# A change to a kernel

A Trainium2 kernel in raw Bass. Each change is traced through the code before it is run; then its result is given, and at the end why.

## The inputs

From the reference program:

~~~python
kernel_name = 'mk_adj_preln_d1_adj_r2_b2a7dd'
_drawn_inputs = setup_inputs
def setup_inputs(seed: int=0):
    np.random.seed(seed)
    _w = jnp.asarray
    def _rec_inputs():
        import jax
        import jax.numpy as jnp
        _gk = jax.random.key(seed)
        x = 7.22e-05 + 1 * jax.random.normal(jax.random.fold_in(_gk, 1), (4096, 512), jnp.float32)
        _a = jax.random.bernoulli(jax.random.fold_in(_gk, 2), 0.00195312, (4096, 4096))
        _a = jnp.logical_or(_a, jnp.swapaxes(_a, -1, -2))
        _a = jnp.logical_or(_a, jnp.eye(4096, dtype=bool))
        _af = _a.astype(jnp.float32)
        adj = _af
        return (x, adj)
    x, adj = _rec_inputs()
    def _L0_gnn_setup():
        import jax, jax.numpy as jnp
        import numpy as np
        N = 4096
        D = 512
        key = jax.random.key(seed)
        ks = jax.random.split(key, 13)
        w_scale = 1.0 / np.sqrt(D)
        inp = {'query': jax.random.normal(ks[0], (N, D), dtype=jnp.float32), 'key': jax.random.normal(ks[1], (N, D), dtype=jnp.float32), 'value': jax.random.normal(ks[2], (N, D), dtype=jnp.float32), 'adj_matrix': jax.random.randint(ks[3], (N, N), 0, 2).astype(jnp.float32), 'Wq': jax.random.normal(ks[4], (D, D), dtype=jnp.float32) * w_scale, 'bq': jax.random.normal(ks[5], (D,), dtype=jnp.float32) * 0.01, 'Wk': jax.random.normal(ks[6], (D, D), dtype=jnp.float32) * w_scale, 'bk': jax.random.normal(ks[7], (D,), dtype=jnp.float32) * 0.01, 'Wv': jax.random.normal(ks[8], (D, D), dtype=jnp.float32) * w_scale, 'bv': jax.random.normal(ks[9], (D,), dtype=jnp.float32) * 0.01, 'Wm': jax.random.normal(ks[10], (D, D), dtype=jnp.float32) * w_scale, 'bm': jax.random.normal(ks[11], (D,), dtype=jnp.float32) * 0.01}
        return inp
    _L0_gnn_all = _L0_gnn_setup()
    _L0_gnn_in = {k: v for k, v in _L0_gnn_all.items() if k in ('key', 'value', 'Wq', 'bq', 'Wk', 'bk', 'Wv', 'bv', 'Wm', 'bm')}
    del _L0_gnn_all
    return {'x': x, 'adj': adj, 'L0_gnn_key': _L0_gnn_in['key'], 'L0_gnn_value': _L0_gnn_in['value'], 'L0_gnn_Wq': _L0_gnn_in['Wq'], 'L0_gnn_bq': _L0_gnn_in['bq'], 'L0_gnn_Wk': _L0_gnn_in['Wk'], 'L0_gnn_bk': _L0_gnn_in['bk'], 'L0_gnn_Wv': _L0_gnn_in['Wv'], 'L0_gnn_bv': _L0_gnn_in['bv'], 'L0_gnn_Wm': _L0_gnn_in['Wm'], 'L0_gnn_bm': _L0_gnn_in['bm']}
def setup_inputs(seed=0):
    import zlib
    import numpy as np
    out = dict(_drawn_inputs(seed))
    spreads = {}
    factors = {'L0_gnn_bq': 64.0, 'L0_gnn_bk': 64.0, 'L0_gnn_bv': 6.089, 'L0_gnn_bm': 5.69}
    for name, (base, spread) in spreads.items():
        noise = np.random.default_rng([zlib.crc32(name.encode()), seed]).standard_normal(out[name].shape)
        drawn = base * np.exp(spread * noise) if base else spread * noise
        out[name] = jnp.asarray(drawn.astype(out[name].dtype))
    for name, factor in factors.items():
        out[name] = (out[name] * factor).astype(out[name].dtype)
    return out
~~~

## The kernel

This version passes the check below. Parts that the changes do not touch are left out, as marked.

~~~python
import concourse.bass as bass
from concourse import mybir
from contextlib import ExitStack
def adjacency_attention(nc, x, adj, key, value, Wq, bq, Wk, bk, Wv, bv, Wm, bm, out):
    fp32 = mybir.dt.float32
    fp16 = mybir.dt.float16
    bf16 = mybir.dt.bfloat16
    i32 = mybir.dt.int32
    ALU = mybir.AluOpType
    ACT = mybir.ActivationFunctionType
    X = mybir.AxisListType.X
    ABSMAX = bass.bass_isa.ReduceOp.absmax
    P = 128
    N, D = x.shape
    M = key.shape[0]
    ND = D // P
    CW = 512
    CM = CW // P
    NC = M // CW
    NB = N // P
    STEPS = NB * NC
    PASS = 2 * NC
    NPASS = STEPS // PASS
    LAG_T = 9
    LAG_V = 10
    NPAIR = NC // 2
    ADJ_SLOTS = 4
    EPS = 1e-5
    ROOT = float(N) ** 0.5
    TOP = 8192.0
    PSCALE = 16384.0
    EXPONENT = 0x7F800000
    assert ROOT == 64.0 and NC == 8 and N % (2 * P) == 0 and M % CW == 0 and D == 4 * P
    ctx = ExitStack()
    with ctx:
        def sb(name, shape, dt=fp32):
            return ctx.enter_context(nc.sbuf_tensor(name, shape, dt))
        def sem(name):
            return ctx.enter_context(nc.semaphore(name))
        Kbuf = sb("Kbuf", [P, NC * 2048])
        Vbuf = sb("Vbuf", [P, M // P * D])
        Zbuf = sb("Zbuf", [P, 2, NC * CW])
        adjb = sb("adjb", [P, ADJ_SLOTS, CW])
        A_sb = sb("A_sb", [P, 2, ND, D], fp16)
        B_sb = sb("B_sb", [P, 2, ND, D], fp16)
        xq = sb("xq", [P, D])
        ho = sb("ho", [P, 2, ND, P], fp16)
        osb = sb("osb", [P, D])
        xr = sb("xr", [P, D])
        qT = sb("qT", [P, 2, 2, ND, P], fp16)
        pT = sb("pT", [P, 2, 2, CM, P], fp16)
        drop = sb("drop", [P, CW])
        qbias = sb("qbias", [P, D])
        obias = sb("obias", [P, D])
        ident = sb("ident", [P, P])
        bqc = sb("bqc", [P, ND])
        bkc = sb("bkc", [P, ND])
        bvc = sb("bvc", [P, ND])
        wcol = sb("wcol", [P, ND + 1])
        wpair = sb("wpair", [P, ND, 2], fp16)
        ksum = sb("ksum", [P, NC])
# ... lines 62 to 73 left out
        rs = sb("rs", [P, 2, 4])
        unit = sb("unit", [P, 2])
        cmx = sb("cmx", [P, 2, NC])
        smx = sb("smx", [P, 2, 3])
        psums = sb("psums", [P, 2, NPAIR])
        rsum = sb("rsum", [P, 2])
        def bank(name):
            return ctx.enter_context(nc.psum_tensor(name, [P, 512], fp32))
        S = [bank("S0"), bank("S1")]
        T = [bank("T0"), bank("T1")]
        O = [bank("O0"), bank("O1")]
        M0, M1 = bank("M0"), bank("M1")
        z0, z1 = Zbuf[:, 0, :], Zbuf[:, 1, :]
        def weight(z, at):
            return z[:, at:at + ND * D].rearrange("p (k d) -> p k d", k=ND)
        Wq_sb, Wk_sb = weight(z0, 0), weight(z0, ND * D)
        Wv_sb = weight(z1, 0)
        Wm_sb = weight(B_sb[:, :, :, :].rearrange("p a k d -> p (a k d)").bitcast(fp32), 0)
        WmT = weight(z0, ND * D)
        bqrep = pT[:, :, :, :, :].rearrange("p a b m n -> p (a b m n)").bitcast(fp32)[:, 0:ND * P]\
            .rearrange("p (k n) -> p k n", k=ND)
        bvrep = osb[:, :].rearrange("p (k n) -> p k n", k=ND)
        START = [T[0], T[1], O[0], O[1]]
        FILLS = ["A"] * ND + ["Wm^T"] * ND + ["B"] * (ND - 1) + [0] * ND + ["B"] + [1] * ND + ["bias"]
        FIRST_KEYS = 2
        for g in range(FIRST_KEYS, NC):
            FILLS += [g] * ND
        ASIDE = {2 * ND + ND - 1 + ND: S[0], FILLS.index("bias"): S[1]}
        def bank_of(n):
            return ASIDE[n] if n in ASIDE else START[sum(k not in ASIDE for k in range(n)) % len(START)]
        def last_in_bank(n):
            return max((k for k in range(n) if bank_of(k) is bank_of(n)), default=None)
        def read_by_act(n):
            return FILLS[n] == "Wm^T"
        def reads(n, by_act):
            return sum(read_by_act(k) == by_act for k in range(n + 1))
        def last_fill(what):
            return max(n for n, f in enumerate(FILLS) if f == what)
        ACT_SQUARES = [4, 5, 6, 6]
        V_SQUARES = [1, 2, 3, 4, 5, 6, 8, 10]
        V_TILES = [0] * 8 + [4 * n for n in range(9)]
        V_FIRST = V_TILES.count(0) - 1
        HS = 512.0
        def k_stage(g):
            at = Kbuf[:, (g + 1) * 2048:(g + 2) * 2048] if g < NC - 1 else z1[:, 2048:4096]
            return at.rearrange("p (j d) -> p j d", j=CM)
        def k_pair(g, half, s):
            at = (g * 2 + half) * ND * CW + s * CW
            return Kbuf[:, :].bitcast(fp16)[:, at:at + CW]
        V_PARTS = [(g * CM, CM) for g in range(NC - 1)] + [(M // P - 4, 2), (M // P - 2, 1), (M // P - 1, 1)]
        def v_stage(j, n=1):
            if j >= M // P - 2:
                return (xr, osb)[j - (M // P - 2)][:, :]
            return Vbuf[:, (j + 2) * D:(j + 2 + n) * D]
        def v_pair(j, half):
            at = (2 * j + half) * D
            return Vbuf[:, :].bitcast(fp16)[:, at:at + D]
        def blk(ap, s):
            return ap[:, s * P:(s + 1) * P]
        w_in = [sem(f"w_in{k}") for k in range(ND)]
        m_in, wv_in, bm_in = sem("m_in"), sem("wv_in"), sem("bm_in")
        b_in = sem("b_in")
        k_in = [sem(f"k_in{g}") for g in range(NC)]
        v_in = [sem(f"v_in{g}") for g in range(len(V_PARTS))]
        x_in = sem("x_in")
        x2_in = sem("x2_in")
        adj_in = [sem(f"adj_in{s}") for s in range(ADJ_SLOTS)]
        stored = sem("stored")
        ident_ready = sem("ident_ready")
# ... lines 143 to 185 left out
        q_ready = sem("q_ready")
        scores_done = sem("scores_done")
        z1_ready = sem("z1_ready")
        abs_ready = sem("abs_ready")
        drop_ready = sem("drop_ready")
        cmax_ready = sem("cmax_ready")
        rowmax_ready = sem("rowmax_ready")
        smax_ready = sem("smax_ready")
        exp_done = sem("exp_done")
        pT_done = sem("pT_done")
        p_hi = sem("p_hi")
        p_lo = sem("p_lo")
        pv_done = sem("pv_done")
        rsum_ready = sem("rsum_ready")
        osb_ready = sem("osb_ready")
        oTp_done = sem("oTp_done")
        oT_ready = sem("oT_ready")
        outp_done = sem("outp_done")
        xr_ready = sem("xr_ready")
        res_ready = sem("res_ready")
        Q_SMALL = 10
        def wait(eng, s, v):
            if not (isinstance(v, int) and v <= 0):
                eng.wait_ge(s, v)
        class Step:
            def __init__(self, i, j):
                self.t, self.j, self.c, self.p = PASS * i + j, j, j % NC, (j // NC) % 2
                self.b = 2 * i + j // NC
                fixed = isinstance(i, int)
                t, b = (self.t, self.b) if fixed else (PASS + j, 2 + j // NC)
                late = fixed and i > 0
                self.has_scores = not late or t < STEPS
                self.has_max = t >= 1 and (not late or t - 1 < STEPS)
                self.has_T = t >= LAG_T and (not late or t - LAG_T < STEPS)
                self.has_V = t >= LAG_V and (not late or t - LAG_V < STEPS)
                self.has_prep = not late or b + 1 < NB
                self.has_exp = b >= 1 and (not late or b - 1 < NB)
                self.has_out = b >= 2 and (not late or b - 2 < NB)
                self.more_adj = not late or t + ADJ_SLOTS < STEPS
                self.more_x = not late or b + 2 < NB
                self.pair = NPAIR * 2 * i + (j - LAG_T) // 2
                self.adj_n = (PASS // ADJ_SLOTS) * i + j // ADJ_SLOTS
        def by_pool(j):
            return j % 4 == 3 and j > 3
        def in_pairs(eng, j):
            n = sum(by_pool(k) == by_pool(j) for k in range(j + 1))
            eng.wait_ge(v_ready2 if by_pool(j) else v_ready, n)
        LAST = LAG_V + 5
        FIRST = 2
        def run(engine, step):
            for i in range(FIRST):
                for j in range(PASS):
                    step(Step(i, j))
            with engine.Fori(FIRST, NPASS - 1) as i:
                for j in range(PASS):
                    step(Step(i, j))
            for j in range(PASS):
                step(Step(NPASS - 1, j))
            for j in range(LAST):
                step(Step(NPASS, j))
        block = ctx.enter_context(nc.Block())
        @block.sync
        def _(sp):
            def load_adj(b, c, slot):
                sp.dma_start(adjb[:, slot, :], adj[bass.ds(b * P, P), c * CW:(c + 1) * CW])\
                    .then_inc(adj_in[slot], 16)
            kv = key.rearrange("(g j p) d -> g p j d", p=P, j=CM)
            vv = value.rearrange("(j p) d -> p j d", p=P)
            wqv, wkv = [w.rearrange("(p k) d -> p k d", k=ND) for w in (Wq, Wk)]
            for k in range(ND):
                sp.dma_start(Wq_sb[:, k, :], wqv[:, k, :]).then_inc(w_in[k], 16)
                sp.dma_start(Wk_sb[:, k, :], wkv[:, k, :]).then_inc(w_in[k], 16)
            sp.dma_start(xq[:, :], x[0:P, :]).then_inc(x_in, 16)
            sp.dma_start(Wm_sb, Wm.rearrange("(k p) d -> p k d", p=P)).then_inc(m_in, 16)
            sp.dma_start(Wv_sb, Wv.rearrange("(p k) d -> p k d", k=ND)).then_inc(wv_in, 16)
            for g in range(NC):
                sp.dma_start(k_stage(g), kv[g, :, :, :]).then_inc(k_in[g], 16)
            for t in range(ADJ_SLOTS):
                load_adj(0, t, t)
            for g, (j, m) in enumerate(V_PARTS):
                if g == 4:
                    sp.wait_ge(qTp_done, 1)
                    sp.dma_start(xq[:, :], x[P:2 * P, :]).then_inc(x_in, 16)
                if g == len(V_PARTS) - 1:
                    sp.wait_ge(start_mm, last_fill("bias") + 1)
                sp.dma_start(v_stage(j, m).rearrange("p (j d) -> p j d", j=m), vv[:, j:j + m, :])\
                    .then_inc(v_in[g], 16)
            def step(s):
                if s.has_scores and s.more_adj:
                    wait(sp, z1_ready, s.t + 1)
                    load_adj(s.b + (s.c + ADJ_SLOTS) // NC, (s.c + ADJ_SLOTS) % NC, s.j % ADJ_SLOTS)
                if s.c == 0 and s.has_out:
                    o = s.b - 2
                    wait(sp, stored, 16 * o)
                    sp.dma_start(xr[:, :], x[bass.ds(o * P, P), :]).then_inc(x2_in, 16)
                if s.c == 6 and s.more_x:
                    wait(sp, qTp_done, s.b + 2)
                    sp.dma_start(xq[:, :], x[bass.ds((s.b + 2) * P, P), :]).then_inc(x_in, 16)
                if s.c == 7 and s.has_out:
                    o = s.b - 2
                    wait(sp, res_ready, o + 1)
                    sp.dma_start(out[bass.ds(o * P, P), :], xr[:, :]).then_inc(stored, 16)
            run(sp, step)
            sp.wait_ge(res_ready, NB)
            sp.dma_start(out[(NB - 1) * P:NB * P, :], xr[:, :]).then_inc(stored, 16)
            sp.wait_ge(stored, 16 * NB)
        @block.gpsimd
        def _(pool):
            pool.memset(mhalf[:, :], -0.5)
            pool.memset(half[:, :], 0.5)
            pool.memset(hscale[:, :], HS)
            pool.memset(eps[:, :], EPS)
            pool.memset(ident[:, :], 0.0).then_inc(ident_ready, 1)
            pool.wait_ge(ident_ready, 1)
            pool.affine_select(out=ident[:, :], in_=ident[:, :], compare_op=ALU.not_equal, fill=1.0,
                               base=0, pattern=[[-1, P]], channel_multiplier=1).then_inc(ident_ready, 1)
            def rstd_of(n):
                wait(pool, stats_ready, n)
                nc.gpsimd.tensor_tensor(rstd[:, 0:1], mv[:, 1:2], eps[:, :], ALU.add).then_inc(var_ready, 1)
                wait(pool, var_ready, n)
                nc.gpsimd.tensor_tensor(rstd[:, 1:2], rstd[:, 0:1], mhalf[:, :], ALU.pow).then_inc(root_ready, 1)
                wait(pool, root_ready, n)
                nc.gpsimd.tensor_tensor(rstd[:, 2:3], rstd[:, 1:2], hscale[:, :], ALU.mult).then_inc(rstd_ready, 1)
            rstd_of(1)
            def over_rows(dst, src, ready, done):
                wait(pool, *ready)
                nc.gpsimd.partition_all_reduce(dst, src, P, ABSMAX).then_inc(done, 1)
            over_rows(wmax[:, 1, 0:2], wmax[:, 0, 0:2], (wmax_ready, 1), wmax_all)
            over_rows(wst[:, 1:2], wst[:, 0:1], (w_small, 1), w_all)
            over_rows(wmax[:, 1, 2:4], wmax[:, 0, 2:4], (wmax_ready, 2), wmax_all)
            over_rows(kst[:, 2:3], kst[:, 0:1], (k_small, 1), k_root)
            pool.wait_ge(k_root, 1)
            nc.gpsimd.tensor_tensor(kst[:, 1:2], kst[:, 2:3], half[:, :], ALU.pow).then_inc(k_all, 1)
            def step(s):
                if s.c == 0 and s.has_prep:
                    rstd_of(s.b + 2)
                if isinstance(s.t, int) and s.t == V_FIRST - 1:
                    over_rows(vst[:, 2:3], vst[:, 0:1], (v_small, 1), v_root)
                    pool.wait_ge(v_root, 1)
                    nc.gpsimd.tensor_tensor(vst[:, 1:2], vst[:, 2:3], half[:, :], ALU.pow).then_inc(v_all, 1)
                if isinstance(s.t, int) and s.t < len(V_TILES) - 1:
                    for j in range(V_TILES[s.t], V_TILES[s.t + 1]):
                        if by_pool(j):
                            pool.wait_ge(v_hi, j + 1)
                            nc.gpsimd.tensor_scalar(v_stage(j), v_stage(j), vst[:, 4:5], None, ALU.mult).then_inc(v_scaled, 1)
                            pool.wait_ge(v_scaled, j // 4)
                            nc.gpsimd.tensor_tensor(v_pair(j, 1), v_stage(j), v_pair(j, 0), ALU.subtract)\
                                .then_inc(v_ready2, 1)
                if s.c == 2 and s.has_out:
                    wait(pool, x2_in, 16 * (s.b - 1))
                    nc.gpsimd.tensor_tensor(xr[:, :], xr[:, :], obias[:, :], ALU.add).then_inc(xr_ready, 1)
            run(pool, step)
        @block.tensor
        def _(pe):
            def split_product(ps, lhs, rhs, start, stop):
                nc.tensor.matmul(ps, lhs[0], rhs[0], start=start, stop=False)
                nc.tensor.matmul(ps, lhs[0], rhs[1], start=False, stop=False)
                return nc.tensor.matmul(ps, lhs[1], rhs[0], start=False, stop=stop)
            def transpose_x(n):
                wait(pe, xn_ready, n)
                wait(pe, q_ready, n - 1)
                for s in range(ND):
                    last = nc.tensor.transpose(blk(M0, s), blk(xq, s), ident[:, :])
                last.then_inc(xT_done, 1)
            def project_q(n, out_before):
                wait(pe, hT_ready, n)
                for h in range(2):
                    for s in range(ND):
                        nc.tensor.matmul(M0[:, 0:2], ho[:, h, s, :], wpair[:, s, :],
                                         start=(h == 0 and s == 0), stop=(h == 1 and s == ND - 1))
                wait(pe, res_ready, out_before)
                for s in range(ND):
                    last = split_product(M1[:, :], [ho[:, h, s, :] for h in range(2)],
                                         [A_sb[:, h, s, :] for h in range(2)], s == 0, s == ND - 1)
                last.then_inc(qp_done, 1)
            def transpose_q(n):
                wait(pe, q_scaled, n)
                for s in range(ND):
                    last = nc.tensor.transpose(blk(M0, s), blk(xq, s), ident[:, :])
                last.then_inc(qTp_done, 1)
            fill = 0
            def bank_of_next():
                before = last_in_bank(fill)
                if before is not None:
                    by_act = read_by_act(before)
                    pe.wait_ge(start_act if by_act else start_dve, reads(before, by_act))
                elif fill in ASIDE:
                    pe.wait_ge(aside_read, 2)
                return bank_of(fill)
            def filled(last):
                nonlocal fill
                last.then_inc(start_mm, 1)
                fill += 1
            for k in range(ND):
                pe.wait_ge(w_in[k], 32)
                for s in range(ND):
                    last = nc.tensor.matmul(START[s][:, :], Wq_sb[:, k, s * P:(s + 1) * P], Wk_sb[:, k, :],
                                            start=(k == 0), stop=(k == ND - 1))
                    if k == ND - 1:
                        filled(last)
            pe.wait_ge(reps_ready, 1)
            for k in range(ND):
                last = nc.tensor.matmul(S[0][:, :], bqrep[:, k, :], Wk_sb[:, k, :], start=(k == 0), stop=(k == ND - 1))
# ... lines 389 to 393 left out
            last.then_inc(aside_mm, 1)
            pe.wait_ge(ident_ready, 2)
            transpose_x(1)
            pe.wait_ge(m_in, 16)
            wmv = Wm_sb.rearrange("f s (e k) -> f s k e", k=ND)
            for k in range(ND):
# ... lines 400 to 402 left out
                filled(last)
            pe.wait_ge(start_dve, ND)
            pe.wait_ge(w_ready, 1)
            project_q(1, 0)
            pe.wait_ge(wv_in, 16)
            def product_b(s):
                ps = bank_of_next()
                if s == 0:
                    pe.wait_ge(start_act, ND)
                for k in range(ND):
                    last = nc.tensor.matmul(ps[:, :], Wv_sb[:, k, s * P:(s + 1) * P], WmT[:, k, :],
                                            start=(k == 0), stop=(k == ND - 1))
                filled(last)
            def transpose_key(g):
                pe.wait_ge(k_in[g], 16)
                for s in range(ND):
                    ps = bank_of_next()
                    for m in range(CM):
                        last = nc.tensor.transpose(blk(ps, m), k_stage(g)[:, m, s * P:(s + 1) * P], ident[:, :])
                    filled(last)
# ... lines 423 to 433 left out
            def step(s):
                if s.has_scores:
                    if s.c == 0:
                        wait(pe, q_ready, s.b + 1)
                    if isinstance(s.t, int) and s.t < NC:
                        n = last_fill(s.t)
                        if s.t < len(ASIDE):
                            n = max(n, sorted(ASIDE)[s.t])
                        pe.wait_ge(start_dve, reads(n, False))
                    wait(pe, z1_ready, s.t - 1)
                    for f in range(ND):
                        last = split_product(S[s.j % 2][:, :], [qT[:, s.p, h, f, :] for h in range(2)],
                                             [k_pair(s.c, h, f) for h in range(2)], f == 0, f == ND - 1)
                    last.then_inc(scores_done, 1)
                if isinstance(s.t, int) and s.t < NC - FIRST_KEYS:
                    transpose_key(s.t + FIRST_KEYS)
                if s.has_T:
                    ju = s.j - LAG_T
                    if ju % 2 == 0:
                        wait(pe, exp_done, s.pair + 1)
                    wait(pe, p_lo, s.t - LAG_T - 1)
                    probs = Zbuf[:, (ju // NC) % 2, (ju % NC) * CW:(ju % NC + 1) * CW]
                    for m in range(CM):
                        last = nc.tensor.transpose(blk(T[ju % 2], m), blk(probs, m), ident[:, :])
                    last.then_inc(pT_done, 1)
                if s.has_V:
                    jw = s.j - LAG_V
                    wait(pe, p_lo, s.t - LAG_V + 1)
                    if jw % NC == 0:
                        wait(pe, osb_ready, s.b - 2)
                    if isinstance(s.t, int) and s.t < LAG_V + NC:
                        for m in range(CM):
                            in_pairs(pe, (s.t - LAG_V) * CM + m)
                    for m in range(CM):
                        tile = (jw % NC) * CM + m
                        last = split_product(O[(jw // NC) % 2][:, :], [pT[:, jw % 2, h, m, :] for h in range(2)],
                                             [v_pair(tile, h) for h in range(2)],
                                             jw % NC == 0 and m == 0, jw % NC == NC - 1 and m == CM - 1)
                    last.then_inc(pv_done, 1)
                if s.c == 2 and s.has_prep:
                    transpose_x(s.b + 2)
                if s.c == 3 and s.has_prep:
                    project_q(s.b + 2, s.b - 2)
                if s.c == 4 and s.has_out:
                    o = s.b - 2
                    wait(pe, osb_ready, o + 1)
                    if s.has_prep:
                        wait(pe, q_small, Q_SMALL * (s.b + 1) + 1)
                    wait(pe, res_ready, o)
                    for f in range(ND):
                        last = nc.tensor.transpose(blk(M1, f), blk(osb, f), ident[:, :])
                    last.then_inc(oTp_done, 1)
                if s.c == 5 and s.has_prep:
                    transpose_q(s.b + 2)
                if s.c == 6 and s.has_out:
                    wait(pe, oT_ready, s.b - 1)
                    for f in range(ND):
                        last = split_product(M1[:, :], [ho[:, h, f, :] for h in range(2)],
                                             [B_sb[:, h, f, :] for h in range(2)], f == 0, f == ND - 1)
                    last.then_inc(outp_done, 1)
            run(pe, step)
        @block.scalar
        def _(act):
            act.dma_start(bqc[:, :], bq.rearrange("(p k) -> p k", k=ND)).then_inc(b_in, 16)
            act.dma_start(bkc[:, :], bk.rearrange("(p k) -> p k", k=ND)).then_inc(b_in, 16)
            act.dma_start(bvc[:, :], bv.rearrange("(p k) -> p k", k=ND)).then_inc(b_in, 16)
            act.dma_start(obias[:, :], bm.partition_broadcast(P)).then_inc(bm_in, 16)
            def h_T(n, out_before):
                wait(act, xT_done, n)
                wait(act, outp_done, out_before)
                nc.scalar.activation(ho[:, 0, :, :].rearrange("p s n -> p (s n)"), M0[:, :], ACT.Relu).then_inc(h_hi, 1)
            def q_high(n, p):
                wait(act, qTp_done, n)
                nc.scalar.activation(qT[:, p, 0, :, :].rearrange("p s n -> p (s n)"), M0[:, :], ACT.Copy).then_inc(q_hi, 1)
            fill = 0
            def high_of(dst, scale):
                nonlocal fill
                act.wait_ge(start_mm, fill + 1)
                nc.scalar.activation(dst, bank_of(fill)[:, :], ACT.Copy, scale=scale).then_inc(start_hi, 1)
                fill += 1
            def key_high(g):
                for s in range(ND):
                    high_of(k_pair(g, 0, s), kst[:, 4:5])
            def square_key(g):
                act.wait_ge(k_in[g], 16)
                if g > 0:
                    act.wait_ge(k_sum, g)
                scrap = Kbuf[:, 0:2048].bitcast(bf16)[:, 0:CM * D]
                nc.scalar.activation(scrap, k_stage(g).rearrange("p j d -> p (j d)"), ACT.Square,
                                     accum_out=ksum[:, g:g + 1]).then_inc(k_sum, 1)
            act.wait_ge(a_small, 5)
            for s in range(ND):
                high_of(A_sb[:, 0, s, :], ast[:, 4:5])
            act.wait_ge(aside_mm, 1)
            nc.scalar.activation(qbias[:, :], S[0][:, :], ACT.Copy).then_inc(aside_read, 1)
            square_key(0)
            act.wait_ge(aside_mm, 2)
            nc.scalar.activation(wcol[:, :], S[1][:, 0:ND + 1], ACT.Copy, scale=1.0 / ROOT).then_inc(aside_read, 1)
            h_T(1, 0)
            for k in range(ND):
                act.wait_ge(start_mm, fill + 1)
                nc.scalar.activation(WmT[:, k, :], bank_of(fill)[:, :], ACT.Copy).then_inc(start_act, 1)
                fill += 1
            for g in range(1, ACT_SQUARES[0]):
                square_key(g)
            act.wait_ge(b_small, 5)
            for s in range(ND - 1):
                high_of(B_sb[:, 0, s, :], bst[:, 4:5])
                if s == 1:
                    q_high(1, 0)
                for g in range(ACT_SQUARES[s], ACT_SQUARES[s + 1]):
                    square_key(g)
            act.wait_ge(k_small, 5)
            key_high(0)
            high_of(B_sb[:, 0, ND - 1, :], bst[:, 4:5])
            key_high(1)
            fill += 1
            def square_value(g):
                j, m = V_PARTS[g]
                act.wait_ge(v_in[g], 16)
                if g > 0:
                    act.wait_ge(v_sum, g)
                else:
                    act.wait_ge(k_sum2, NC - ACT_SQUARES[-1])
                scrap = pT[:, :, :, :, :].rearrange("p a b m n -> p (a b m n)").bitcast(bf16)[:, 0:m * D]
                nc.scalar.activation(scrap, v_stage(j, m), ACT.Square, accum_out=vsum[:, g:g + 1]).then_inc(v_sum, 1)
            def value_high(j):
                if j == 0:
                    act.wait_ge(v_small, 5)
                if j >= 2:
                    in_pairs(act, j - 2)
                nc.scalar.activation(v_pair(j, 0), v_stage(j), ACT.Copy, scale=vst[:, 4:5]).then_inc(v_hi, 1)
            for g in range(V_SQUARES[0]):
                square_value(g)
            def step(s):
                if s.has_T:
                    ju = s.j - LAG_T
                    wait(act, pT_done, s.t - LAG_T + 1)
                    wait(act, pv_done, s.t - LAG_T - 1)
                    nc.scalar.activation(pT[:, ju % 2, 0, :, :].rearrange("p m n -> p (m n)"), T[ju % 2][:, :],
                                         ACT.Copy, scale=PSCALE).then_inc(p_hi, 1)
                if isinstance(s.t, int) and s.t < NC - FIRST_KEYS:
                    key_high(s.t + FIRST_KEYS)
                if s.has_scores:
                    wait(act, z1_ready, s.t + 1)
                    wait(act, cmax_ready, s.t)
                    nc.scalar.activation(drop[:, :], Zbuf[:, s.p, s.c * CW:(s.c + 1) * CW], ACT.Abs).then_inc(abs_ready, 1)
                if s.c % 2 == 0 and s.has_exp:
                    k, pp = s.c // 2, 1 - s.p
                    if k == 0:
                        wait(act, smax_ready, 2 * s.b)
                    at = Zbuf[:, pp, 2 * k * CW:2 * (k + 1) * CW]
                    nc.scalar.activation(at, at, ACT.Exp, bias=smx[:, pp, 1:2], scale=smx[:, pp, 2:3],
                                         accum_out=psums[:, pp, k:k + 1]).then_inc(exp_done, 1)
                if isinstance(s.t, int) and s.t < len(V_TILES) - 1:
                    for j in range(V_TILES[s.t], V_TILES[s.t + 1]):
                        value_high(j)
                if s.c == 2 and s.has_prep:
                    h_T(s.b + 2, s.b - 2)
                if s.c == 4 and s.has_out:
                    wait(act, oTp_done, s.b - 1)
                    if s.has_prep:
                        wait(act, qp_done, s.b + 2)
                    nc.scalar.activation(ho[:, 0, :, :].rearrange("p s n -> p (s n)"), M1[:, :], ACT.Copy).then_inc(oT_hi, 1)
                if s.c == 5 and s.has_prep:
                    q_high(s.b + 2, 1 - s.p)
                if isinstance(s.t, int) and s.t < len(V_SQUARES) - 1:
                    for g in range(V_SQUARES[s.t], V_SQUARES[s.t + 1]):
                        square_value(g)
            run(act, step)
        @block.vector
        def _(dve):
            def row_stats(n):
                wait(dve, x_in, 16 * n)
                nc.vector.bn_stats(bn[:, :], xq[:, :]).then_inc(bn_ready, 1)
            def mean_var():
                nc.vector.bn_aggr(mv[:, :], bn[:, :]).then_inc(stats_ready, 1)
            def normalise(n):
                wait(dve, rstd_ready, n)
                nc.vector.tensor_scalar(xq[:, :], xq[:, :], mv[:, 0:1], rstd[:, 2:3], ALU.subtract, ALU.mult)\
                    .then_inc(xn_ready, 1)
            def row_scales(n):
                first = Q_SMALL * (n - 1)
                wait(dve, qp_done, n)
                nc.vector.scalar_tensor_tensor(out=xq[:, :], in0=M1[:, :], scalar=ast[:, 5:6], in1=qbias[:, :],
                                               op0=ALU.mult, op1=ALU.add).then_inc(q_small, 1)
                wait(dve, q_small, first + 1)
                nc.vector.tensor_reduce(qst[:, 0:1], xq[:, :], X, ALU.max, apply_absolute_value=True).then_inc(q_small, 1)
# ... lines 622 to 625 left out
                nc.vector.tensor_scalar(qst[:, 5:6], qst[:, 4:5], wst[:, 5:6], wcol[:, ND:ND + 1],
                                        ALU.mult, ALU.add).then_inc(q_small, 1)
                wait(dve, q_small, first + 4)
                nc.vector.tensor_scalar(qst[:, 2:3].bitcast(i32), qst[:, 1:2].bitcast(i32), EXPONENT, None,
# ... lines 630 to 632 left out
                wait(dve, q_small, first + 7)
                nc.vector.tensor_scalar(xq[:, :], xq[:, :], qst[:, 3:4], TOP, ALU.mult, ALU.mult).then_inc(q_scaled, 1)
            def row_units(n, p):
                first = Q_SMALL * (n - 1)
                wait(dve, q_small, first + 7)
                nc.vector.tensor_scalar(unit[:, p:p + 1], qst[:, 2:3], kunit, None, ALU.mult).then_inc(q_small, 1)
                nc.vector.tensor_scalar(rs[:, p, 0:1], qst[:, 3:4], kper, None, ALU.mult).then_inc(q_small, 1)
                wait(dve, q_small, first + 9)
                nc.vector.tensor_scalar(rs[:, p, 3:4], qst[:, 5:6], rs[:, p, 0:1], None, ALU.mult)
                nc.vector.tensor_scalar(rs[:, p, 1:2], rs[:, p, 0:1], 1e-5, None, ALU.mult)
                nc.vector.tensor_scalar(rs[:, p, 2:3], rs[:, p, 0:1], -1e9, None, ALU.mult).then_inc(q_small, 1)
            def h_low(n):
                wait(dve, h_hi, n)
                nc.vector.scalar_tensor_tensor(out=ho[:, 1, :, :].rearrange("p s n -> p (s n)"), in0=M0[:, :], scalar=0.0,
                                               in1=ho[:, 0, :, :].rearrange("p s n -> p (s n)"),
                                               op0=ALU.max, op1=ALU.subtract).then_inc(hT_ready, 1)
            def oT_low(n):
                wait(dve, oT_hi, n)
                nc.vector.tensor_tensor(ho[:, 1, :, :].rearrange("p s n -> p (s n)"), M1[:, :],
                                        ho[:, 0, :, :].rearrange("p s n -> p (s n)"), ALU.subtract).then_inc(oT_ready, 1)
            def q_low(n, p):
                wait(dve, q_hi, n)
                nc.vector.tensor_tensor(qT[:, p, 1, :, :].rearrange("p s n -> p (s n)"), M0[:, :],
                                        qT[:, p, 0, :, :].rearrange("p s n -> p (s n)"), ALU.subtract).then_inc(q_ready, 1)
# ... lines 657 to 667 left out
            def scale_of(st, chain, least, top, unit_of):
                nc.vector.tensor_scalar_max(st[:, 0:1], st[:, 1:2], least).then_inc(chain, 1)
                dve.wait_ge(chain, 2)
                nc.vector.tensor_scalar(st[:, 2:3].bitcast(i32), st[:, 0:1].bitcast(i32), EXPONENT, None,
                                        ALU.bitwise_and).then_inc(chain, 1)
                dve.wait_ge(chain, 3)
                nc.vector.reciprocal(st[:, 3:4], st[:, 2:3]).then_inc(chain, 1)
                nc.vector.tensor_scalar(st[:, 5:6], st[:, 2:3], unit_of, None, ALU.mult)
                dve.wait_ge(chain, 4)
                nc.vector.tensor_scalar(st[:, 4:5], st[:, 3:4], top, None, ALU.mult)
                nc.vector.tensor_scalar(st[:, 6:7], st[:, 3:4], 1.0 / unit_of, None, ALU.mult).then_inc(chain, 1)
            fill = 0
            def low_of(high, low, scale):
                nonlocal fill
                dve.wait_ge(start_hi, sum(f not in ("Wm^T", "bias") for f in FILLS[:fill + 1]))
                nc.vector.scalar_tensor_tensor(out=low, in0=bank_of(fill)[:, :], scalar=scale, in1=high,
                                               op0=ALU.mult, op1=ALU.subtract).then_inc(start_dve, 1)
                fill += 1
            def largest(at, weights):
                for n, w in enumerate(weights):
                    last = nc.vector.tensor_reduce(wmax[:, 0, at + n:at + n + 1], w.rearrange("p k d -> p (k d)"), X,
                                                   ALU.max, apply_absolute_value=True)
                last.then_inc(wmax_ready, 1)
            def scale_of_product(st, chain, at, n, unit_of):
                dve.wait_ge(wmax_all, n)
                nc.vector.tensor_tensor(st[:, 1:2], wmax[:, 1, at:at + 1], wmax[:, 1, at + 1:at + 2], ALU.mult)\
                    .then_inc(chain, 1)
                dve.wait_ge(chain, 1)
                scale_of(st, chain, 2.0 ** -40, 2 * TOP / D, unit_of)
# ... lines 697 to 706 left out
            dve.wait_ge(w_small, 5)
            nc.vector.tensor_scalar(wpair[:, :, 0], wcol[:, 0:ND], wst[:, 4:5], None, ALU.mult).then_inc(w_hi, 1)
            dve.wait_ge(w_hi, 1)
            nc.vector.scalar_tensor_tensor(out=wpair[:, :, 1], in0=wcol[:, 0:ND], scalar=wst[:, 4:5], in1=wpair[:, :, 0],
                                           op0=ALU.mult, op1=ALU.subtract).then_inc(w_ready, 1)
            h_low(1)
            dve.wait_ge(m_in, 16)
# ... lines 714 to 717 left out
            def square_key(g):
                dve.wait_ge(k_in[g], 16)
                dve.wait_ge(aside_mm, 2)
                if k2 := g - ACT_SQUARES[-1]:
                    dve.wait_ge(k_sum2, k2)
                rows = k_stage(g).rearrange("p j d -> p (j d)")
                scrap = pT[:, :, :, :, :].rearrange("p a b m n -> p (a b m n)").bitcast(bf16)[:, 0:CM * D]
                nc.vector.tensor_tensor_reduce(out=scrap, in0=rows, in1=rows, scale=1.0, scalar=0.0, op0=ALU.mult,
                                               op1=ALU.add, accum_out=ksum[:, g:g + 1]).then_inc(k_sum2, 1)
            def key_low(g):
                for s in range(ND):
                    low_of(k_pair(g, 0, s), k_pair(g, 1, s), kscale)
            row_scales(1)
            def low_b(s):
                low_of(B_sb[:, 0, s, :], B_sb[:, 1, s, :], bst[:, 4:5])
# ... lines 733 to 750 left out
            fill += 1
            def step(s):
                r = s.p
                z = Zbuf[:, r, s.c * CW:(s.c + 1) * CW]
                if s.has_scores:
                    if s.c == 0:
                        wait(dve, q_small, Q_SMALL * (s.b + 1))
                    wait(dve, scores_done, s.t + 1)
                    wait(dve, adj_in[s.j % ADJ_SLOTS], 16 * (s.adj_n + 1))
                    wait(dve, pT_done, s.t - PASS + 1)
                    wait(dve, drop_ready, s.t)
                    nc.vector.scalar_tensor_tensor(out=z, in0=S[s.j % 2][:, :], scalar=rs[:, r, 3:4],
                                                   in1=adjb[:, s.j % ADJ_SLOTS, :], op0=ALU.add, op1=ALU.mult)\
                        .then_inc(z1_ready, 1)
                if s.has_max:
                    if not s.has_scores:
                        wait(dve, drop_ready, s.t)
                    q, c = (s.j - 1) // NC % 2, (s.j - 1) % NC
                    last = Zbuf[:, q, c * CW:(c + 1) * CW]
# ... lines 770 to 772 left out
                    if s.c == 0:
                        wait(dve, cmax_ready, s.t)
                        nc.vector.tensor_reduce(smx[:, q, 0:1], cmx[:, q, :], X, ALU.max).then_inc(rowmax_ready, 1)
                        wait(dve, exp_done, NPAIR * (s.b - 2))
                        nc.vector.tensor_copy(smx[:, q, 2:3], unit[:, q:q + 1]).then_inc(smax_ready, 1)
                        wait(dve, rowmax_ready, s.b)
                        nc.vector.tensor_scalar(smx[:, q, 1:2], smx[:, q, 0:1], unit[:, q:q + 1], -1.0,
                                                ALU.mult, ALU.mult).then_inc(smax_ready, 1)
                if s.c == 0 and s.has_prep:
                    row_stats(s.b + 2)
                if s.has_T:
                    ju = s.j - LAG_T
                    wait(dve, p_hi, s.t - LAG_T + 1)
                    nc.vector.scalar_tensor_tensor(out=pT[:, ju % 2, 1, :, :].rearrange("p m n -> p (m n)"),
                                                   in0=T[ju % 2][:, :], scalar=PSCALE,
                                                   in1=pT[:, ju % 2, 0, :, :].rearrange("p m n -> p (m n)"),
                                                   op0=ALU.mult, op1=ALU.subtract).then_inc(p_lo, 1)
                if isinstance(s.t, int) and s.t < NC - FIRST_KEYS:
                    key_low(s.t + FIRST_KEYS)
                if s.has_scores:
                    wait(dve, abs_ready, s.t + 1)
                    if s.c == 0 and s.has_prep:
                        wait(dve, bn_ready, s.b + 2)
                    nc.vector.tensor_scalar(drop[:, :], drop[:, :], rs[:, r, 1:2], rs[:, r, 2:3], ALU.is_lt, ALU.mult)\
                        .then_inc(drop_ready, 1)
                if isinstance(s.t, int) and s.t == V_FIRST:
                    dve.wait_ge(v_all, 1)
                    scale_of(vst, v_small, 2.0 ** -40, 2 * TOP, 1.0 / (2 * TOP))
                    dve.wait_ge(v_small, 5)
                    nc.vector.tensor_tensor(ounit[:, :], vst[:, 5:6], bst[:, 5:6], ALU.mult).then_inc(ounit_ready, 1)
                if isinstance(s.t, int) and s.t < len(V_TILES) - 1:
                    for j in range(V_TILES[s.t], V_TILES[s.t + 1]):
# ... lines 805 to 808 left out
                                .then_inc(v_ready, 1)
                if isinstance(s.t, int):
                    if s.t == V_FIRST - 1:
                        dve.wait_ge(v_sum, len(V_PARTS))
                        nc.vector.tensor_reduce(vst[:, 0:1], vsum[:, :], X, ALU.max).then_inc(v_small, 1)
                if s.c == 0 and s.has_prep:
                    mean_var()
                if s.c == 1 and s.has_prep:
                    normalise(s.b + 2)
                if s.c == 1 and s.has_out:
                    o, q = s.b - 2, s.p
                    wait(dve, exp_done, NPAIR * (o + 1))
                    nc.vector.tensor_reduce(rsum[:, 0:1], psums[:, q, :], X, ALU.add).then_inc(rsum_ready, 1)
                    wait(dve, rsum_ready, 2 * o + 1)
                    nc.vector.reciprocal(rsum[:, 1:2], rsum[:, 0:1]).then_inc(rsum_ready, 1)
                    wait(dve, rsum_ready, 2 * o + 2)
                    wait(dve, pv_done, NC * (o + 1))
                    wait(dve, oTp_done, o)
                    nc.vector.tensor_scalar(osb[:, :], O[q][:, :], rsum[:, 1:2], 1.0 / PSCALE, ALU.mult, ALU.mult)\
# ... lines 828 to 837 left out
                if s.c == 6 and s.has_out:
# ... lines 839 to 842 left out
                    nc.vector.scalar_tensor_tensor(out=xr[:, :], in0=M1[:, :], scalar=ounit[:, :], in1=xr[:, :],
                                                   op0=ALU.mult, op1=ALU.add).then_inc(res_ready, 1)
            run(dve, step)
_INS = ["x", "adj", "L0_gnn_key", "L0_gnn_value", "L0_gnn_Wq", "L0_gnn_bq", "L0_gnn_Wk", "L0_gnn_bk",
        "L0_gnn_Wv", "L0_gnn_bv", "L0_gnn_Wm", "L0_gnn_bm"]
_OUTS = [((4096, 512), "float32")]
def kernel(**inputs):
# ... lines 850 to 855 left out
    for name in _INS:
        a = _np.ascontiguousarray(inputs[name])
        arrays[f"in_{name}_dram"] = a
        args.append(nc.dram_tensor(f"in_{name}_dram", a.shape, _mybir.dt.from_np(a.dtype), kind="ExternalInput").ap())
    for i, (shape, dtype) in enumerate(_OUTS):
        dt = _mybir.dt.from_np(_np.dtype(dtype))
        args.append(nc.dram_tensor(f"out_{i}_dram", shape, dt, kind="ExternalOutput").ap())
# ... lines 863 to 866 left out
~~~

## The check

Each version is built for the chip and then run in the instruction-level simulator with its race detector on. The run must end, and the outputs must be finite and agree with the reference within bounds. A version can fail by a data race, a semaphore race, a deadlock, NaN or inf, wrong values, a read of memory that it has not written, or a refusal by the build. The simulator fills memory that was never written with NaN and refuses most reads of bytes that still belong to an earlier tile.

## Change 1, to the kernel above

~~~diff
--- before.py
+++ after.py
@@ -21,10 +21,10 @@
     STEPS = NB * NC
     PASS = 2 * NC
     NPASS = STEPS // PASS
-    LAG_T = 9
-    LAG_V = 10
+    LAG_P = 9
+    LAG_V = 11
     NPAIR = NC // 2
-    ADJ_SLOTS = 4
+    ADJ_SLOTS = 2
     EPS = 1e-5
     ROOT = float(N) ** 0.5
     TOP = 8192.0
@@ -49,6 +49,7 @@
         xr = sb("xr", [P, D])
         qT = sb("qT", [P, 2, 2, ND, P], fp16)
         pT = sb("pT", [P, 2, 2, CM, P], fp16)
+        ph = sb("ph", [P, 2, 2, CW], fp16)
         drop = sb("drop", [P, CW])
         qbias = sb("qbias", [P, D])
         obias = sb("obias", [P, D])
@@ -80,7 +81,7 @@
         def bank(name):
             return ctx.enter_context(nc.psum_tensor(name, [P, 512], fp32))
         S = [bank("S0"), bank("S1")]
-        T = [bank("T0"), bank("T1")]
+        W = [bank("W0"), bank("W1")]
         O = [bank("O0"), bank("O1")]
         M0, M1 = bank("M0"), bank("M1")
         z0, z1 = Zbuf[:, 0, :], Zbuf[:, 1, :]
@@ -93,7 +94,7 @@
         bqrep = pT[:, :, :, :, :].rearrange("p a b m n -> p (a b m n)").bitcast(fp32)[:, 0:ND * P]\
             .rearrange("p (k n) -> p k n", k=ND)
         bvrep = osb[:, :].rearrange("p (k n) -> p k n", k=ND)
-        START = [T[0], T[1], O[0], O[1]]
+        START = [W[0], W[1], O[0], O[1]]
         FILLS = ["A"] * ND + ["Wm^T"] * ND + ["B"] * (ND - 1) + [0] * ND + ["B"] + [1] * ND + ["bias"]
         FIRST_KEYS = 2
         for g in range(FIRST_KEYS, NC):
@@ -128,6 +129,8 @@
         def v_pair(j, half):
             at = (2 * j + half) * D
             return Vbuf[:, :].bitcast(fp16)[:, at:at + D]
+        def probs_of(u):
+            return Zbuf[:, (u // NC) % 2, (u % NC) * CW:(u % NC + 1) * CW]
         def blk(ap, s):
             return ap[:, s * P:(s + 1) * P]
         w_in = [sem(f"w_in{k}") for k in range(ND)]
@@ -192,10 +195,11 @@
         rowmax_ready = sem("rowmax_ready")
         smax_ready = sem("smax_ready")
         exp_done = sem("exp_done")
-        pT_done = sem("pT_done")
+        pT_in = [sem(f"pT_in{s}") for s in range(2)]
         p_hi = sem("p_hi")
         p_lo = sem("p_lo")
         pv_done = sem("pv_done")
+        split_seen, slot_seen = sem("split_seen"), sem("slot_seen")
         rsum_ready = sem("rsum_ready")
         osb_ready = sem("osb_ready")
         oTp_done = sem("oTp_done")
@@ -216,14 +220,15 @@
                 late = fixed and i > 0
                 self.has_scores = not late or t < STEPS
                 self.has_max = t >= 1 and (not late or t - 1 < STEPS)
-                self.has_T = t >= LAG_T and (not late or t - LAG_T < STEPS)
+                self.has_P = t >= LAG_P and (not late or t - LAG_P < STEPS)
                 self.has_V = t >= LAG_V and (not late or t - LAG_V < STEPS)
                 self.has_prep = not late or b + 1 < NB
                 self.has_exp = b >= 1 and (not late or b - 1 < NB)
                 self.has_out = b >= 2 and (not late or b - 2 < NB)
                 self.more_adj = not late or t + ADJ_SLOTS < STEPS
                 self.more_x = not late or b + 2 < NB
-                self.pair = NPAIR * 2 * i + (j - LAG_T) // 2
+                self.pair = NPAIR * 2 * i + (j - LAG_P) // 2
+                self.v_turn = PASS // 2 * i + (j - LAG_V) // 2
                 self.adj_n = (PASS // ADJ_SLOTS) * i + j // ADJ_SLOTS
         def by_pool(j):
             return j % 4 == 3 and j > 3
@@ -274,6 +279,14 @@
                 if s.has_scores and s.more_adj:
                     wait(sp, z1_ready, s.t + 1)
                     load_adj(s.b + (s.c + ADJ_SLOTS) // NC, (s.c + ADJ_SLOTS) % NC, s.j % ADJ_SLOTS)
+                if s.has_P:
+                    u = s.j - LAG_P
+                    wait(sp, p_lo, s.t - LAG_P + 1)
+                    sp.sem_inc(split_seen, 1)
+                    wait(sp, pv_done, s.t - LAG_P - 1)
+                    sp.sem_inc(slot_seen, 1)
+                    sp.dma_start_transpose(pT[:, u % 2, :, :, :].rearrange("p h m n -> p (h m) n"),
+                                           ph[:, u % 2, :, :].rearrange("p h n -> p (h n)")).then_inc(pT_in[u % 2], 16)
                 if s.c == 0 and s.has_out:
                     o = s.b - 2
                     wait(sp, stored, 16 * o)
@@ -286,8 +299,6 @@
                     wait(sp, res_ready, o + 1)
                     sp.dma_start(out[bass.ds(o * P, P), :], xr[:, :]).then_inc(stored, 16)
             run(sp, step)
-            sp.wait_ge(res_ready, NB)
-            sp.dma_start(out[(NB - 1) * P:NB * P, :], xr[:, :]).then_inc(stored, 16)
             sp.wait_ge(stored, 16 * NB)
         @block.gpsimd
         def _(pool):
@@ -447,18 +458,9 @@
                     last.then_inc(scores_done, 1)
                 if isinstance(s.t, int) and s.t < NC - FIRST_KEYS:
                     transpose_key(s.t + FIRST_KEYS)
-                if s.has_T:
-                    ju = s.j - LAG_T
-                    if ju % 2 == 0:
-                        wait(pe, exp_done, s.pair + 1)
-                    wait(pe, p_lo, s.t - LAG_T - 1)
-                    probs = Zbuf[:, (ju // NC) % 2, (ju % NC) * CW:(ju % NC + 1) * CW]
-                    for m in range(CM):
-                        last = nc.tensor.transpose(blk(T[ju % 2], m), blk(probs, m), ident[:, :])
-                    last.then_inc(pT_done, 1)
                 if s.has_V:
                     jw = s.j - LAG_V
-                    wait(pe, p_lo, s.t - LAG_V + 1)
+                    wait(pe, pT_in[jw % 2], 16 * (s.v_turn + 1))
                     if jw % NC == 0:
                         wait(pe, osb_ready, s.b - 2)
                     if isinstance(s.t, int) and s.t < LAG_V + NC:
@@ -566,12 +568,12 @@
             for g in range(V_SQUARES[0]):
                 square_value(g)
             def step(s):
-                if s.has_T:
-                    ju = s.j - LAG_T
-                    wait(act, pT_done, s.t - LAG_T + 1)
-                    wait(act, pv_done, s.t - LAG_T - 1)
-                    nc.scalar.activation(pT[:, ju % 2, 0, :, :].rearrange("p m n -> p (m n)"), T[ju % 2][:, :],
-                                         ACT.Copy, scale=PSCALE).then_inc(p_hi, 1)
+                if s.has_P:
+                    u = s.j - LAG_P
+                    if u % 2 == 0:
+                        wait(act, exp_done, s.pair + 1)
+                    wait(act, pT_in[u % 2], 16 * s.pair)
+                    nc.scalar.activation(ph[:, u % 2, 0, :], probs_of(u), ACT.Copy, scale=PSCALE).then_inc(p_hi, 1)
                 if isinstance(s.t, int) and s.t < NC - FIRST_KEYS:
                     key_high(s.t + FIRST_KEYS)
                 if s.has_scores:
@@ -757,7 +759,7 @@
                         wait(dve, q_small, Q_SMALL * (s.b + 1))
                     wait(dve, scores_done, s.t + 1)
                     wait(dve, adj_in[s.j % ADJ_SLOTS], 16 * (s.adj_n + 1))
-                    wait(dve, pT_done, s.t - PASS + 1)
+                    wait(dve, p_lo, s.t - PASS + 1)
                     wait(dve, drop_ready, s.t)
                     nc.vector.scalar_tensor_tensor(out=z, in0=S[s.j % 2][:, :], scalar=rs[:, r, 3:4],
                                                    in1=adjb[:, s.j % ADJ_SLOTS, :], op0=ALU.add, op1=ALU.mult)\
@@ -780,13 +782,11 @@
                                                 ALU.mult, ALU.mult).then_inc(smax_ready, 1)
                 if s.c == 0 and s.has_prep:
                     row_stats(s.b + 2)
-                if s.has_T:
-                    ju = s.j - LAG_T
-                    wait(dve, p_hi, s.t - LAG_T + 1)
-                    nc.vector.scalar_tensor_tensor(out=pT[:, ju % 2, 1, :, :].rearrange("p m n -> p (m n)"),
-                                                   in0=T[ju % 2][:, :], scalar=PSCALE,
-                                                   in1=pT[:, ju % 2, 0, :, :].rearrange("p m n -> p (m n)"),
-                                                   op0=ALU.mult, op1=ALU.subtract).then_inc(p_lo, 1)
+                if s.has_P:
+                    u = s.j - LAG_P
+                    wait(dve, p_hi, s.t - LAG_P + 1)
+                    nc.vector.scalar_tensor_tensor(out=ph[:, u % 2, 1, :], in0=probs_of(u), scalar=PSCALE,
+                                                   in1=ph[:, u % 2, 0, :], op0=ALU.mult, op1=ALU.subtract).then_inc(p_lo, 1)
                 if isinstance(s.t, int) and s.t < NC - FIRST_KEYS:
                     key_low(s.t + FIRST_KEYS)
                 if s.has_scores:
@@ -815,7 +815,7 @@
                     mean_var()
                 if s.c == 1 and s.has_prep:
                     normalise(s.b + 2)
-                if s.c == 1 and s.has_out:
+                if s.c == 3 and s.has_out:
                     o, q = s.b - 2, s.p
                     wait(dve, exp_done, NPAIR * (o + 1))
                     nc.vector.tensor_reduce(rsum[:, 0:1], psums[:, q, :], X, ALU.add).then_inc(rsum_ready, 1)
~~~

### Trace

1. Hunks in order.
- Constants: `LAG_T` becomes `LAG_P = 9`, `LAG_V` goes 10 to 11, `ADJ_SLOTS` 4 to 2.
- New SBUF `ph` [128, 2, 2, 512] fp16.
- PSUM banks `T` renamed `W`; `START` follows.
- New helper `probs_of`.
- `pT_done` is replaced by `pT_in[2]`; `split_seen` and `slot_seen` are added.
- `Step`: `has_P`, `pair`, `v_turn`.
- SP: a DMA transpose `ph` to `pT` each step; the trailing store is removed.
- PE: the probability transpose is removed; the product waits on `pT_in`.
- ACT and DVE: write the two halves of `ph` from Zbuf.
- DVE: the Zbuf reuse wait becomes `p_lo`; the `osb` block moves from c == 1 to c == 3.

2. Space and names. `ph` takes 2*2*512*2 = 4096 bytes per partition. `adjb` falls from 4*512*4 = 8192 to 4096. The net SBUF change is zero. PSUM keeps eight banks. Semaphores grow by one in total. Every printed use of the old names is altered.

3. Is the last output block lost with the deleted store? `LAST = LAG_V + 5` is now 16, so the tail runs j = 0..15. At j = 15, b = 2*16+1 = 33 and c = 7, so `has_out` holds with o = 31. SP executes `wait(sp, res_ready, o + 1)`, which is 32, and stores rows of block 31. With the old LAST = 15 that step was never reached, which is why the extra store existed. `stored` reaches 16*32, as the final wait asks.

4. Adjacency ring with two slots. Step t loads chunk t+2 into slot t%2 after `z1_ready >= t+1`, so its reader is finished. For t = 0, 1 the preamble loads both slots. The consumer waits 16*(`adj_n`+1) with `adj_n` = 8i + j//2 = t//2. At t = 37 (i = 2, j = 5): adj_n = 18, wait 304, the nineteenth load of slot 1, correct. The last load is issued at t = 253. One load per slot is in flight, so partial counts from two DMAs cannot mix; the Trainium skill's DMA page warns of exactly that mixing.

5. `ph` slot reuse. At t = 9, u = 0: `exp_done >= 1`, `pair` = 0, so the slot wait is skipped. At t = 11, u = 2: pair = 1, wait `pT_in[0] >= 16`, the transpose of u = 0. Mid trip t = 40 (i = 2, j = 8): u global 31, pair = 16 + (-1)//2 = 15, wait `pT_in[1] >= 240`, fifteen transposes, namely u = 1..29. In the code `u % 2` is (-1)%2 = 1, and (-1 // 8) % 2 = 1 with -1 % 8 = 7, so `probs_of` picks half 1, chunk 7, which is chunk 31's place. DVE writes half 1 only after `p_hi >= u+1`, so it inherits the slot wait. SP waits `p_lo >= u+1`, which covers both halves.

6. Is Exp finished when ACT and DVE read Zbuf? Exp pair k of block o runs at step 8(o+1)+2k; the split of chunk 8o+2k runs one step later and waits `exp_done >= pair+1` even though both are on ACT. The odd chunk of the pair is covered by the even one's wait, and DVE by `p_hi`.

7. Zbuf overwrite. Step t rewrites chunk t-16's place after `p_lo >= t-15`, hence after DVE has read chunk t-16, and that read followed the ACT read through `p_hi`. The PE reader is gone, so `pT_done` leaves no hole.

8. `pT` slot reuse. SP at step t writes u = t-9 after `pv_done >= t-10`, that is, products through u-2 = t-11 are done. The product waits `pT_in[jw%2] >= 16*(v_turn+1)`; for u = 0 at t = 11 that is 16, and at t = 40 u = 29, v_turn = 16 + (-3)//2 = 14, wait 240 on slot 1, the fifteenth transpose. Correct.

9. Could startup scraps in `pT` collide with the first transpose? ACT `square_value` writes scraps there through t = 6. DVE at t = `V_FIRST - 1` = 7 waits `v_sum` of all ten parts, and its `p_lo` at t = 9 comes later; SP waits `p_lo >= 1`. The DVE key scraps precede the value scraps through `k_sum2`. `bqrep` is read before them. Ordered.

10. Deadlock trial. SP step t needs z1 of t, p_lo of chunk t-9 (DVE step t), and product t-11 (PE step t). PE step t needs the transpose issued at SP step t-2. ACT step t needs transpose t-11, also SP step t-2. DVE step t needs the load from SP step t-2. SP's own load for t+2 is issued ahead of its new waits. All dependencies therefore point to the same step or earlier, with DVE step t needing ACT step t and not the reverse: ACT's split is ahead of its `z1_ready` wait and needs only older work. SP's waits at c == 6 and c == 7 point at PE c = 5 and DVE c = 6. At t = 6, `qTp_done >= 2` comes from PE t = 5. No cycle.

11. `osb` at c == 3. Block o's last product is now at 8o+7+11 = 8(o+2)+2, c = 2, and `pv_done >= 8(o+1)` is met on PE before its c = 3 work. PE reads `osb` at c = 4 after `osb_ready >= o+1`. Concurrent product at c = 3 is block b-1, in the other O bank. The first product of block b (step 8b+11) waits `osb_ready >= b-1`, releasing the bank of block b-2. `psums[:, q]` is next overwritten one block later behind `smax_ready`, which DVE raises after the waited reduction chain. The other DVE work of c == 3 sits partly in left-out lines (row_scales, step); the printed waits of PE do not demand anything from it before c = 4.

12. W and O start fills. Key transposes finish at t = 5; PE at t = 7 waits `start_dve` for the last fill, before the first O product at t = 11. Value tiles 0..3 are produced at t = 8 and awaited at t = 11 by `in_pairs`.

13. Operand legality. ACT reads fp32 SBUF and writes fp16 SBUF; DVE takes fp32 and fp16 SBUF inputs both starting at partition 0, thus the same quadrant. The transpose is 2-byte, into SBUF, 128 partitions, slot offsets of 2048 bytes, from SP: the Trainium skill's DMA page allows these on HWDGE. Only SP transposes, so the two-stream corruption rule is not touched. Shapes: in [128, 1024], out [128, 8, 128]; block hm of 128 columns goes to out[:, hm, :], as the old block transposes did. Whether the builder takes this three-dimensional output is something the Trainium skill does not say. `sem_inc` raises semaphores nobody awaits, so no count can be misread.

14. Values. The old path split the transposed fp32 numbers by the same scale and subtraction; splitting first and transposing the halves gives the same fp16 pairs.

15. Weighing. No unordered access, miscount or cycle was found. The riskiest new access is the DMA into `pT`, closed by `wait(sp, pv_done, s.t - LAG_P - 1)` together with the `pT_in` wait on PE. The remaining doubt is the builder's acceptance of the SBUF-to-SBUF blocked transpose. The forecast is a pass.

Verdict before the run: it passes the check (chance of passing: 77 in 100).

### Result

The version passed the check. It also gave the right result on a Trainium2 chip.

## Why change 1 passed

A near version failed with a data race:

~~~text
RaceCondition: Single-core race (core 0)
WRITE(out_0_dram) without proper synchronization with prior op WRITE(out_0_dram) that updates stored to 512, but this WRITE only waited on stored >= 496. Both are SDMA packets (numbered per (queue, engine) ring, over the whole run, in the order their producers registered them): prior is packets on HWDGE queue of SP (qSPDynamicHW) engines 0,1,2,3,4,5,6,7,8,9,10,11,12,13,14,15 (#635 on engine 0); current is packets on HWDGE queue of SP (qSPDynamicHW) engines 0,1,2,3,4,5,6,7,8,9,10,11,12,13,14,15 (#636 on engine 0): same ring (engine 0), but no packet from #635 up to (not including) #636 carries  [cut]
[cut]
~~~

From that version to this one:

~~~diff
--- before.py
+++ after.py
@@ -200,4 +200,5 @@
         p_lo = sem("p_lo")
         pv_done = sem("pv_done")
+        split_seen, slot_seen = sem("split_seen"), sem("slot_seen")
         rsum_ready = sem("rsum_ready")
         osb_ready = sem("osb_ready")
@@ -211,6 +212,4 @@
             if not (isinstance(v, int) and v <= 0):
                 eng.wait_ge(s, v)
-        def held(eng, v):
-            return v if isinstance(v, int) else eng.snap(v)
         class Step:
             def __init__(self, i, j):
@@ -283,8 +282,8 @@
                 if s.has_P:
                     u = s.j - LAG_P
-                    split, taken = held(sp, s.t - LAG_P + 1), held(sp, s.t - LAG_P - 1)
-                    sp.wait_ge(ident_ready, 2)
-                    wait(sp, p_lo, split)
-                    wait(sp, pv_done, taken)
+                    wait(sp, p_lo, s.t - LAG_P + 1)
+                    sp.sem_inc(split_seen, 1)
+                    wait(sp, pv_done, s.t - LAG_P - 1)
+                    sp.sem_inc(slot_seen, 1)
                     sp.dma_start_transpose(pT[:, u % 2, :, :, :].rearrange("p h m n -> p (h m) n"),
                                            ph[:, u % 2, :, :].rearrange("p h n -> p (h n)")).then_inc(pT_in[u % 2], 16)
@@ -301,6 +300,4 @@
                     sp.dma_start(out[bass.ds(o * P, P), :], xr[:, :]).then_inc(stored, 16)
             run(sp, step)
-            sp.wait_ge(res_ready, NB)
-            sp.dma_start(out[(NB - 1) * P:NB * P, :], xr[:, :]).then_inc(stored, 16)
             sp.wait_ge(stored, 16 * NB)
         @block.gpsimd
~~~

The place most likely to break was the last output block. With `LAG_V` at 11, `LAST = LAG_V + 5` is 16, so the tail now runs j = 0 to 15. At j = 15, b = 33, c = 7 and o = 31: the c == 7 branch waits `res_ready` for 32 and stores block 31. That is the 32nd store, taking `stored` to 512. The change deletes the store after `run(sp, step)`, so each output row is written once, and `sp.wait_ge(stored, 16 * NB)` awaits all of them.

The near version has the same `LAG_V` but keeps that trailing store. Its `wait_ge(res_ready, NB)` says nothing of the previous store. SP's latest wait on `stored` is the one at c == 0, 16 * 31 = 496. The message reports exactly this: one WRITE of `out_0_dram` taking `stored` to 512, another that waited only for 496. The deciding rule, from the message and the Trainium skill's DMA page, is that one queue does not order two DMA writes; a completion wait does.

In the original kernel `LAST` was 15, the tail ended at j = 14, and the trailing store was the only one for block 31. The near version's other differing lines, about `split_seen` and held wait values, are not named by the message.

The trace in hindsight. Step 3 decided it: it recounts the tail and shows the deleted store had become a second one. Step 2's count of semaphores holds: `pT_done` and two of the four `adj_in` go, two `pT_in`, `split_seen` and `slot_seen` come, so the growth is one. One statement is false, and it does not bear on the result. Step 10, "and not the reverse": ACT also needs DVE in the same step, through `wait(act, z1_ready, s.t + 1)`; no cycle follows because DVE writes z1 before its `p_hi` wait and ACT's split comes before its z1 wait. The run settles step 13's doubt about the three-dimensional transpose output, and the chip result supports it there. Step 11 rested partly on left-out lines.

To carry over. When a lag constant that sets a drain loop's length changes, recount which branches the last steps now reach, and check that any hand-written store after the loop neither repeats nor misses one.
